# A change to a kernel

A Trainium2 kernel in Tile. Each change is traced through the code before it is run; then its result is given, and at the end why.

## The inputs

From the reference program:

~~~python
kernel_name = 'mk_conv_attn_hybrid_d4_conv_nhwc96_6cbbf9'
~~~

The reference program's inputs, by name, type and shape:

~~~text
x: float32 [4, 64, 64, 96]
L0_conv_W_in: float32 [384, 96]
L0_conv_conv_w: float32 [192, 192, 3, 3]
L0_conv_conv_b: float32 [192]
L0_conv_x_proj_w: float32 [38, 192]
L0_conv_dt_proj_w: float32 [192, 6]
L0_conv_dt_proj_b: float32 [192]
L0_conv_A_logs: float32 [192, 16]
L0_conv_Ds: float32 [192]
L0_conv_W_out: float32 [96, 192]
L1_conv_dw_kernel: float32 [3, 3, 1, 96]
L1_conv_dw_bias: float32 [96]
L1_conv_pw_kernel: float32 [1, 1, 96, 96]
L1_conv_pw_bias: float32 [96]
L1_conv_gamma: float32 [96]
L1_conv_beta: float32 [96]
L1_conv_moving_mean: float32 [96]
L1_conv_moving_var: float32 [96]
L2_attn_Wqkv: float32 [96, 288]
L2_attn_bqkv: float32 [288]
L2_attn_Wff: float32 [96, 96]
L2_attn_bff: float32 [96]
L2_ffn_W1: float32 [384, 96]
L2_ffn_b1: float32 [384]
L2_ffn_W2: float32 [96, 384]
L2_ffn_b2: float32 [96]
L3_attn_w1: float32 [192, 96]
L3_attn_bn1_gamma: float32 [192]
L3_attn_bn1_beta: float32 [192]
L3_attn_bn1_mean: float32 [192]
L3_attn_bn1_var: float32 [192]
L3_attn_r: float32 [192, 192]
L3_attn_i: float32 [192, 192]
L3_attn_rb: float32 [192]
L3_attn_ib: float32 [192]
L3_attn_w2: float32 [96, 192]
L3_attn_bn2_gamma: float32 [96]
L3_attn_bn2_beta: float32 [96]
L3_attn_bn2_mean: float32 [96]
L3_attn_bn2_var: float32 [96]
L3_ffn_W1: float32 [384, 96]
L3_ffn_b1: float32 [384]
L3_ffn_W2: float32 [96, 384]
L3_ffn_b2: float32 [96]
~~~

## The kernel

This version passes the check below.

~~~python
from contextlib import ExitStack
import numpy as np
import concourse.bass as bass
import concourse.tile as tile
from concourse import mybir
from concourse._compat import with_exitstack
F32 = mybir.dt.float32
F16 = mybir.dt.float16
F8 = mybir.dt.float8e5
AF = mybir.ActivationFunctionType
ALU = mybir.AluOpType
PSUM = bass.MemoryType.PSUM
DRAM = bass.MemoryType.DRAM
NB = 4
HW = 64
L = HW * HW
C = 96
DI = 192
NS = 16
NG = DI // 8
RK = 6
BLK = 512
NBLK = L // BLK
RPB = BLK // HW
HID = 384
N1 = 64
def conv_taps():
    return [(1, 1)] + [(y, x) for y in range(3) for x in range(3) if (y, x) != (1, 1)]
def tap_window(ky, kx, r0):
    dy, dx = ky - 1, kx - 1
    ra, rb = max(0, -dy - r0), min(RPB, HW - dy - r0)
    ca, cb = max(0, -dx), min(HW, HW - dx)
    return dy, dx, ra, rb, ca, cb
CH = 1024
NCH = L // CH
@with_exitstack
def layer0(ctx: ExitStack, tc: tile.TileContext, a: dict, x1):
    nc = tc.nc
    cp = ctx.enter_context(tc.tile_pool(name="a_const", bufs=1))
    big = ctx.enter_context(tc.tile_pool(name="a_big", bufs=1))
    wk = ctx.enter_context(tc.tile_pool(name="a_work", bufs=1))
    dr = ctx.enter_context(tc.tile_pool(name="a_dram", bufs=1, space=DRAM))
    ps = ctx.enter_context(tc.tile_pool(name="a_psum", bufs=1, space=PSUM))
    def const(name, shape, src):
        t = cp.tile(shape, F32, tag=name, name=name)
        nc.sync.dma_start(t, src)
        return t
    gavg = const("gavg", [C, C], a["gavg"])
    w_in = const("w_in", [C, 2 * DI], a["w_inT"])
    conv_w = const("conv_w", [C, 2, 9, DI], a["convT"])
    conv_b = const("conv_b", [C, 2], a["conv_b"])
    xproj = const("xproj", [C, 2, RK + 2 * NS], a["xprojT"])
    dt_w = const("dt_w", [RK, DI], a["dt_wT"])
    dt_b = const("dt_b", [C, 2], a["dt_b"])
    w_out = const("w_out", [C, 2, C], a["w_outT"])
    red = const("red", [128, 32], a["red"])
    d4 = const("d4", [C, 2], a["ds"])
    nega = const("nega", [128, NG], a["a_logs"])
    nc.vector.tensor_scalar(d4, d4, 4.0, None, ALU.mult)
    nc.scalar.activation(nega, nega, AF.Exp)
    one = cp.tile([C, 2], F32, tag="one", name="one")
    nc.vector.memset(one[:, 0:1], 1.0)
    nc.vector.memset(one[:, 1:2], -1.0)
    nc.vector.tensor_scalar(nega, nega, -1.0, None, ALU.mult)
    def dram(name, shape):
        return [dr.tile(shape, F32, tag=f"{name}{b}", name=f"{name}{b}") for b in range(NB)]
    delta_s = [dram("delta_s", [DI, L]), dram("deltaT_s", [DI, L])]
    du_s = [dram("du_s", [DI, L]), dram("duT_s", [DI, L])]
    bc_s = [dram("bc_s", [2 * NS, L]), dram("bcT_s", [2 * NS, L])]
    y_s = [dram("y_s", [DI, L]), dram("yT_s", [DI, L])]
    y2_s = dram("y2_s", [DI, L])
    ud_s = dram("ud_s", [DI, L])
    sz_s = dram("sz_s", [DI, L])
    def k2(name, shape=(C, BLK)):
        return wk.tile(list(shape), F32, tag="k2", name=name, bufs=11)
    def k10(name):
        return wk.tile([C, RPB + 2, HW], F32, tag="k10", name=name, bufs=2)
    def pre_psum(name, rows=C, cols=BLK):
        t = ps.tile([128, BLK], F32, tag="pre", name=name, bufs=3)
        return t[:rows, :cols]
    ordered = [False]
    def natural_exp():
        ins = nc.scalar.preload_act_table_set("natural_log_exp_and_others")
        if not ordered[0]:
            tc.keep_in_program_order(ins)
    def turn(src, dst):
        n = src.shape[0]
        yield "short"
        t = wk.tile([C, L], F32, tag="turn", name="turn")
        nc.sync.dma_start(t[:n, :], src)
        for q in range(NCH):
            yield "short"
            o = wk.tile([C, CH], F32, tag="turned", name="turned", bufs=2)
            w = CH // HW
            nc.scalar.copy(
                o[:n, :].rearrange("p (w h) -> p w h", h=HW),
                t[:n, :].rearrange("p (h w) -> p w h", w=HW)[:, q * w : (q + 1) * w, :],
            )
            nc.scalar.dma_start(dst[:, q * CH : (q + 1) * CH], o[:n, :])
    def pre(b):
        x = a["xT"][:, b * L : (b + 1) * L]
        stats = wk.tile([C, NBLK, 6], F32, tag="stats", name="stats")
        for i in range(0, NBLK, 2):
            yield "short"
            for k in (i, i + 1):
                xs = k2("xs")
                nc.sync.dma_start(xs, x[:, k * BLK : (k + 1) * BLK])
                nc.vector.bn_stats(stats[:, k, :], xs)
        yield "short"
        mv = wk.tile([C, 2], F32, tag="mv", name="mv")
        nc.vector.bn_aggr(mv, stats.rearrange("p a b -> p (a b)"))
        gn = wk.tile([C, 4], F32, tag="gn", name="gn", bufs=2)
        pm = pre_psum("pm", C, 1)
        nc.tensor.matmul(pm, lhsT=gavg, rhs=mv[:, 0:1], start=True, stop=True)
        yield "short"
        nc.vector.tensor_copy(gn[:, 2:3], pm)
        nc.vector.tensor_tensor(gn[:, 3:4], mv[:, 0:1], gn[:, 2:3], ALU.subtract)
        nc.vector.tensor_tensor(gn[:, 3:4], gn[:, 3:4], gn[:, 3:4], ALU.mult)
        nc.vector.tensor_tensor(gn[:, 3:4], gn[:, 3:4], mv[:, 1:2], ALU.add)
        pv = pre_psum("pv", C, 1)
        nc.tensor.matmul(pv, lhsT=gavg, rhs=gn[:, 3:4], start=True, stop=True)
        yield "short"
        nc.vector.tensor_scalar(gn[:, 3:4], pv, 1e-5, None, ALU.add)
        yield "long"
        nc.scalar.activation(gn[:, 3:4], gn[:, 3:4], AF.Sqrt)
        natural_exp()
        yield "short"
        nc.vector.reciprocal(gn[:, 0:1], gn[:, 3:4])
        nc.vector.tensor_tensor(gn[:, 1:2], gn[:, 2:3], gn[:, 0:1], ALU.mult)
        nc.vector.tensor_scalar(gn[:, 1:2], gn[:, 1:2], -1.0, None, ALU.mult)
        def rows_of(i):
            r0 = RPB * i
            return r0, max(r0 - 1, 0), min(r0 + RPB + 1, HW)
        def load_x(i):
            _, lo, hi = rows_of(i)
            xb = k10("xb")
            nc.sync.dma_start(
                xb[:, : hi - lo, :], x[:, lo * HW : hi * HW].rearrange("p (r w) -> p r w", w=HW)
            )
            return xb
        nxt = load_x(0)
        late = []
        for i in range(NBLK):
            r0, lo, hi = rows_of(i)
            n = hi - lo
            cols = slice(i * BLK, (i + 1) * BLK)
            def store(dst, src):
                late.append((dst, src))
            def flush():
                for dst, src in late:
                    nc.sync.dma_start(dst, src)
                late.clear()
            yield "short"
            flush()
            xb = nxt
            nc.scalar.activation(
                xb[:, :n, :], xb[:, :n, :], AF.Identity, scale=gn[:, 0:1], bias=gn[:, 1:2]
            )
            if i + 1 < NBLK:
                nxt = load_x(i + 1)
            xp = wk.tile([C, 2, RPB + 2, HW], F32, tag="xp", name="xp")
            parts = ((0, 5), (5, n))
            def project(c):
                ps_ = []
                for ra, rb in parts:
                    p = pre_psum("p_xp", C, (rb - ra) * HW)
                    nc.tensor.matmul(
                        p, lhsT=w_in[:, c * C : (c + 1) * C], rhs=xb[:, ra:rb, :],
                        start=True, stop=True,
                    )
                    ps_.append(p)
                return ps_
            def projected(c, ps_):
                for (ra, rb), p in zip(parts, ps_):
                    nc.scalar.copy(xp[:, c, ra:rb, :], p.rearrange("p (r w) -> p r w", w=HW))
            p0 = project(0)
            yield "short"
            projected(0, p0)
            p1 = project(1)
            yield "short"
            projected(1, p1)
            u = wk.tile([C, 2, BLK], F32, tag="u", name="u", bufs=2)
            def conv(oc):
                p = pre_psum("p_conv")
                pr = p.rearrange("p (r w) -> p r w", w=HW)
                todo = [(t, kc) for t in conv_taps() for kc in range(2)]
                for k, ((ky, kx), kc) in enumerate(todo):
                    dy, dx, ra, rb, ca, cb = tap_window(ky, kx, r0)
                    at = r0 + dy - lo
                    nc.tensor.matmul(
                        pr[:, ra:rb, ca:cb],
                        lhsT=conv_w[:, kc, ky * 3 + kx, oc * C : (oc + 1) * C],
                        rhs=xp[:, kc, at + ra : at + rb, ca + dx : cb + dx],
                        start=(k == 0), stop=(k == len(todo) - 1),
                    )
                return p
            def gate(c):
                p = pre_psum("p_z")
                nc.tensor.matmul(
                    p, lhsT=w_in[:, DI + c * C : DI + (c + 1) * C],
                    rhs=xb[:, r0 - lo : r0 - lo + RPB, :], start=True, stop=True,
                )
                return p
            pc = [conv(0)]
            yield "short"
            pc.append(conv(1))
            yield "short"
            pz = [gate(0)]
            yield "long"
            nc.scalar.activation(u[:, 0, :], pc[0], AF.Silu, bias=conv_b[:, 0:1])
            pz.append(gate(1))
            nc.scalar.activation(u[:, 1, :], pc[1], AF.Silu, bias=conv_b[:, 1:2])
            for c in range(2):
                sz = k2("sz")
                nc.scalar.activation(sz, pz[c], AF.Silu)
                nc.scalar.dma_start(sz_s[b][c * C : (c + 1) * C, cols], sz)
            natural_exp()
            yield "short"
            for c in range(2):
                ud = k2("ud")
                nc.scalar.mul(ud, u[:, c, :], d4[:, c : c + 1])
                nc.scalar.dma_start(ud_s[b][c * C : (c + 1) * C, cols], ud)
            px = pre_psum("p_xd", RK + 2 * NS)
            for c in range(2):
                nc.tensor.matmul(
                    px, lhsT=xproj[:, c, :], rhs=u[:, c, :], start=(c == 0), stop=(c == 1)
                )
            yield "short"
            xd = k2("xd", (RK + 2 * NS, BLK))
            nc.scalar.copy(xd, px)
            nc.scalar.dma_start(bc_s[0][b][:, cols], xd[RK : RK + 2 * NS, :])
            def step(c):
                p = pre_psum("p_dt")
                nc.tensor.matmul(
                    p, lhsT=dt_w[:, c * C : (c + 1) * C], rhs=xd[:RK, :], start=True, stop=True
                )
                return p
            def exponentials(c, p):
                e, r = k2("e"), k2("r")
                nc.scalar.activation(e, p, AF.Abs, bias=dt_b[:, c : c + 1])
                nc.scalar.activation(r, p, AF.Relu, bias=dt_b[:, c : c + 1])
                nc.scalar.activation(e, e, AF.Exp, scale=-1.0)
                return e, r
            def logarithms(e):
                w, lg = k2("w"), k2("lg")
                nc.scalar.activation(w, e, AF.Identity, bias=one[:, 0:1])
                nc.scalar.activation(lg, w, AF.Ln)
                nc.scalar.activation(w, w, AF.Identity, bias=one[:, 1:2])
                return w, lg
            def sums(c, e, r, w, lg):
                rows = slice(c * C, (c + 1) * C)
                nc.gpsimd.tensor_tensor(w, w, e, ALU.subtract)
                nc.gpsimd.tensor_tensor(r, r, lg, ALU.add)
                yield "short"
                nc.gpsimd.tensor_tensor(r, r, w, ALU.subtract)
                store(delta_s[0][b][rows, cols], r)
                du = k2("du")
                nc.gpsimd.tensor_tensor(du, r, u[:, c, :], ALU.mult)
                store(du_s[0][b][rows, cols], du)
            pd = step(0)
            yield "short"
            e0, r0_ = exponentials(0, pd)
            pd = step(1)
            yield "short"
            w0, lg0 = logarithms(e0)
            yield "short"
            e1, r1 = exponentials(1, pd)
            for k in sums(0, e0, r0_, w0, lg0):
                yield k
                flush()
                w1, lg1 = logarithms(e1)
            yield "short"
            flush()
            for k in sums(1, e1, r1, w1, lg1):
                yield k
        yield "short"
        flush()
    def turns(b):
        yield from turn(bc_s[0][b], bc_s[1][b])
        for c in range(2):
            rows = slice(c * C, (c + 1) * C)
            yield from turn(delta_s[0][b][rows, :], delta_s[1][b][rows, :])
            yield from turn(du_s[0][b][rows, :], du_s[1][b][rows, :])
    def turn_back(b):
        for c in range(2):
            rows = slice(c * C, (c + 1) * C)
            yield from turn(y_s[1][b][rows, :], y2_s[b][rows, :])
    def post(b):
        def load(i, c):
            rows, cols = slice(c * C, (c + 1) * C), slice(i * BLK, (i + 1) * BLK)
            ts = []
            for name, src in (("y_in", y_s[0]), ("u_in", ud_s), ("y2_in", y2_s), ("sz_in", sz_s)):
                t = k2(name)
                nc.sync.dma_start(t, src[b][rows, cols])
                ts.append(t)
            return ts
        yield "short"
        held = load(0, 0)
        for i in range(NBLK):
            cols = slice(i * BLK, (i + 1) * BLK)
            p = pre_psum("p_out")
            for c in range(2):
                yield "short"
                y, u, y2, sz = held
                if (i, c) != (NBLK - 1, 1):
                    held = load(i + c, 1 - c)
                nc.gpsimd.tensor_tensor(y, y, u, ALU.add)
                nc.gpsimd.tensor_tensor(y, y, y2, ALU.add)
                yield "short"
                nc.gpsimd.tensor_tensor(y, y, sz, ALU.mult)
                nc.tensor.matmul(p, lhsT=w_out[:, c, :], rhs=y, start=(c == 0), stop=(c == 1))
            xr = k2("xr")
            nc.sync.dma_start(xr, a["xT"][:, b * L + i * BLK : b * L + (i + 1) * BLK])
            yield "short"
            nc.vector.tensor_tensor(xr, p, xr, ALU.add)
            nc.scalar.activation(xr, xr, AF.Relu)
            nc.scalar.dma_start(x1[b][:, cols], xr)
    def chunk(q):
        return slice(q * CH, (q + 1) * CH)
    halves = [(b, o) for b in range(NB) for o in ((0, 1) if b < NB - 1 else (1, 0))]
    phases = [(b, g, o) for b, o in halves for g in range(NG)]
    N = len(phases)
    dls, Bs, Ss, reps, pys = {}, {}, {}, {}, {}
    def load_delta(n, q):
        if n < N:
            b, g, o = phases[n]
            t = dls[n, q] = big.tile([128, CH], F32, tag="dl", name="dl", bufs=6)
            nc.sync.dma_start(
                t, delta_s[o][b][g * 8 : g * 8 + 8, chunk(q)].unsqueeze(0).broadcast_to([NS, 8, CH])
            )
    def load_du(n, q):
        if n < N:
            b, g, o = phases[n]
            t = Bs[n, q] = big.tile([128, CH], F32, tag="B", name="B", bufs=8)
            nc.sync.dma_start(
                t, du_s[o][b][g * 8 : g * 8 + 8, chunk(q)].unsqueeze(0).broadcast_to([NS, 8, CH])
            )
    def load_rep(h, k, q):
        if h < len(halves):
            b, o = halves[h]
            t = reps[h, k, q] = big.tile([128, CH], F32, tag=f"rep{k}", name=f"rep{k}", bufs=NCH)
            nc.sync.dma_start(
                t,
                bc_s[o][b][k * NS : (k + 1) * NS, chunk(q)].unsqueeze(1).broadcast_to([NS, 8, CH]),
            )
    def times_b(n, q):
        if n < N:
            nc.gpsimd.tensor_tensor(Bs[n, q], Bs[n, q], reps[n // NG, 0, q], ALU.mult)
    def times_c(n, q):
        if n >= 0:
            nc.gpsimd.tensor_tensor(Ss[n, q], Ss[n, q], reps[n // NG, 1, q], ALU.mult)
    def decay(n, q):
        if n < N:
            pa = ps.tile([128, CH], F32, tag="pa", name="pa", bufs=2)
            g = phases[n][1]
            nc.scalar.activation(pa, dls[n, q], AF.Exp, scale=nega[:, g : g + 1])
            return pa
    def reduce(n, q):
        if n < 0:
            return
        if q % 2 == 1:
            pys[n, q // 2] = ps.tile([128, BLK], F32, tag="py", name="py")
        py = pys[n, q // 2]
        for k in range(2):
            at = 32 * (2 * (q % 2) + k)
            nc.tensor.matmul(
                py[at : at + 32, :], lhsT=red, rhs=Ss[n, q][:, k * BLK : (k + 1) * BLK],
                start=True, stop=True,
            )
    def result(n, half):
        if n < 0:
            return
        b, g, o = phases[n]
        ys = wk.tile([128, BLK], F32, tag="ys", name="ys", bufs=2)
        nc.scalar.copy(ys, pys.pop((n, half)))
        for j in range(4):
            i = 4 * half + j
            nc.scalar.dma_start(
                y_s[o][b][g * 8 : g * 8 + 8, i * BLK : (i + 1) * BLK], ys[32 * j : 32 * j + 8, :]
            )
    aside = []
    first = []
    def piece(long=True):
        while aside:
            if not first:
                first.append(next(aside[0], None))
            if first[0] == "long" and not long:
                return False
            if first.pop() is not None:
                first.append(next(aside[0], None))
                return True
            aside.pop(0)
        return False
    def surroundings(h):
        b, o = halves[h]
        if h % 2 == 0:
            if h == 0:
                yield from turns(0)
            if b > 0:
                yield from turn_back(b - 1)
                yield from post(b - 1)
            if b + 1 < NB:
                yield from pre(b + 1)
                yield from turns(b + 1)
        elif b + 1 == NB:
            yield from turn_back(b)
    for _ in pre(0):
        pass
    for q in range(NCH):
        load_rep(0, 0, q)
        load_du(0, q)
        load_delta(0, q)
        times_b(0, q)
    for q in range(NCH):
        load_rep(0, 1, q)
        load_du(1, q)
    with tc.manual_schedule():
        ordered[0] = True
        pa = decay(0, 0)
        last = {}
        for n in range(N + 1):
            h = n // NG
            end = n == N
            for q in range(NCH):
                if q == 0:
                    load_du(n + 1, 3) if n > 0 else None
                if q < 2:
                    load_delta(n + 1, q)
                if n % NG == 0 and n > 0 and q > 0:
                    load_rep(h, 1, q - 1)
                later = decay(n, q + 1) if q < 3 else decay(n, 2)
                if q == 0:
                    times_c(n - 1, 0)
                times_b(n + 1, q)
                if q == 0:
                    result(n - 1, 1)
                if q < 2:
                    reduce(n - 1, 1 - q)
                if q == 2:
                    result(n - 1, 0)
                if end:
                    continue
                s = Ss[n, q] = big.tile([128, CH], F32, tag="S", name="S", bufs=6)
                nc.vector.tensor_tensor_scan(
                    s, pa, Bs[n, q], Ss[n, q - 1][:, CH - 1 : CH] if q else 0.0, ALU.mult, ALU.add
                )
                if q < 3:
                    pa = later
                last[0] = later
            if end:
                break
            if n % NG == 0 and n > 0:
                load_rep(h, 1, 3)
            if n % NG == 1:
                aside.append(surroundings(h))
            for k, q in enumerate(reversed(range(NCH))):
                if k < 2:
                    load_delta(n + 1, 2 + k)
                if k > 0:
                    load_du(n + 2, k - 1)
                if n % NG == NG - 2:
                    load_rep(h + 1, 0, k)
                if k == 1:
                    pa, later = later, decay(n, 1)
                elif k == 2:
                    pa, later = later, decay(n, 0)
                elif k == 3:
                    pa, later = later, decay(n + 1, 0)
                R = Bs[n, q]
                nc.vector.tensor_tensor_scan(
                    R[:, ::-1], pa[:, ::-1], R[:, ::-1],
                    Bs[n, q + 1][:, 0:1] if k else 0.0, ALU.mult, ALU.add,
                )
                nc.vector.tensor_tensor(Ss[n, q], Ss[n, q], R, ALU.add)
                if k > 0:
                    times_c(n, q + 1)
                if k > 1:
                    reduce(n, q + 2)
                for _ in range(2 if k == 0 else 1):
                    piece(long=k == 0)
            pa = later
        while piece():
            pass
    ordered[0] = False
    for _ in post(NB - 1):
        pass
@with_exitstack
def layers123(ctx: ExitStack, tc: tile.TileContext, a: dict, x1, out):
    nc = tc.nc
    cp = ctx.enter_context(tc.tile_pool(name="b_const", bufs=1))
    big = ctx.enter_context(tc.tile_pool(name="b_big", bufs=2))
    setup = ExitStack()
    tmp = setup.enter_context(tc.tile_pool(name="b_setup", bufs=4))
    ps = ctx.enter_context(tc.tile_pool(name="b_psum", bufs=6, space=PSUM))
    def psum(name, rows=128, cols=BLK, tag="mm", bufs=6):
        return ps.tile([128, BLK], F32, tag=tag, name=name, bufs=bufs)[:rows, :cols]
    turn = [0]
    def evacuate(dst, src, relu=False):
        turn[0] ^= 1
        if turn[0]:
            nc.scalar.activation(dst, src, AF.Relu if relu else AF.Copy)
        elif relu:
            nc.vector.tensor_scalar(dst, src, 0.0, None, ALU.max)
        else:
            nc.vector.tensor_copy(dst, src)
    def const(name, shape, src):
        t = cp.tile(shape, F32, tag=name, name=name)
        nc.sync.dma_start(t, src)
        return t
    def scratch(name, shape):
        return tmp.tile(shape, F32, tag="w_tmp", name=name)
    ident = const("ident", [128, 128], a["ident"])
    mean_w = const("mean_w", [C, C], a["mean_w"])
    head_mask = const("head_mask", [C, C], a["head_mask"])
    dft1 = const("dft1", [128, 2, N1], a["dft1"])
    idft1 = const("idft1", [128, 2, N1], a["idft1"])
    def rsqrt(t, eps):
        nc.vector.tensor_scalar(t, t, eps, None, ALU.add)
        nc.scalar.activation(t, t, AF.Sqrt)
        nc.vector.reciprocal(t, t)
    pw = const("pw", [C, C], a["pw"])
    dw = const("dw", [C, 9], a["dw"])
    l1v = const("l1v", [C, 6], a["l1v"])
    taps = cp.tile([C, 9, C], F32, tag="taps", name="taps")
    for t in range(9):
        nc.vector.tensor_scalar(taps[:, t, :], pw, dw[:, t : t + 1], None, ALU.mult)
    l1s = cp.tile([C, 2], F32, tag="l1s", name="l1s")
    nc.vector.tensor_copy(l1s[:, 0:1], l1v[:, 5:6])
    rsqrt(l1s[:, 0:1], 1e-3)
    nc.vector.tensor_tensor(l1s[:, 0:1], l1s[:, 0:1], l1v[:, 2:3], ALU.mult)
    p = psum("p_dwb", C, 1)
    nc.tensor.matmul(p, lhsT=pw, rhs=l1v[:, 0:1], start=True, stop=True)
    nc.vector.tensor_tensor(l1s[:, 1:2], p, l1v[:, 1:2], ALU.add)
    nc.vector.tensor_tensor(l1s[:, 1:2], l1s[:, 1:2], l1v[:, 4:5], ALU.subtract)
    nc.vector.tensor_tensor(l1s[:, 1:2], l1s[:, 1:2], l1s[:, 0:1], ALU.mult)
    nc.vector.tensor_tensor(l1s[:, 1:2], l1s[:, 1:2], l1v[:, 3:4], ALU.add)
    wk_a = const("wk_a", [C + 1, C], a["wk_a"])
    wv_a = const("wv_a", [C + 1, C], a["wv_a"])
    wqT = const("wqT", [C, C], a["wqT"])
    bq = const("bq", [C, 1], a["bq"])
    wff = const("wff", [C, C], a["wff"])
    bff = const("bff", [C, 1], a["bff"])
    def quantised(name, shape, src):
        t = scratch(name + "_f", shape)
        nc.sync.dma_start(t, src)
        q = cp.tile(shape, F8, tag=name, name=name)
        nc.vector.tensor_copy(q, t, saturate=False)
        return q
    def ffn_weights(n):
        w1 = quantised(f"w1_{n}", [C, HID], a[f"{n}_W1T"])
        w2 = quantised(f"w2_{n}", [128, 3, C], a[f"{n}_W2T"])
        biases = []
        for k, shape in (("b1", [128, 3]), ("b2", [C, 1])):
            q = quantised(f"{k}q_{n}", shape, a[f"{n}_{k}"])
            t = cp.tile(shape, F32, tag=f"{k}_{n}", name=f"{k}_{n}")
            nc.vector.tensor_copy(t, q)
            biases.append(t)
        return w1, w2, *biases
    ffn2 = ffn_weights("L2")
    ffn3 = ffn_weights("L3")
    w1s = cp.tile([C + 1, DI], F32, tag="w1s", name="w1s")
    bn1 = {k: scratch(f"bn1_{k}", [C + 1, DI]) for k in ("gamma", "beta", "mean", "var")}
    for k, t in bn1.items():
        nc.sync.dma_start(t, a[f"bn1_{k}"].broadcast_to([C + 1, DI]))
    nc.sync.dma_start(w1s[0:C, :], a["w1T"])
    rsqrt(bn1["var"], 1e-5)
    nc.vector.tensor_tensor(bn1["gamma"], bn1["gamma"], bn1["var"], ALU.mult)
    nc.vector.tensor_tensor(w1s[0:C, :], w1s[0:C, :], bn1["gamma"][0:C, :], ALU.mult)
    nc.vector.tensor_tensor(bn1["mean"], bn1["mean"], bn1["gamma"], ALU.mult)
    nc.vector.tensor_tensor(bn1["beta"], bn1["beta"], bn1["mean"], ALU.subtract)
    nc.vector.tensor_copy(w1s[C : C + 1, :], bn1["beta"][C : C + 1, :])
    filt = cp.tile([128, DI], F32, tag="filt", name="filt")
    nc.sync.dma_start(filt[0:N1, :], a["rd"].broadcast_to([N1, DI]))
    nc.sync.dma_start(filt[N1:128, :], a["idg"].broadcast_to([N1, DI]))
    imp = cp.tile([128, DI], F32, tag="imp", name="imp")
    nc.vector.memset(imp, 0.0)
    nc.sync.dma_start(imp[0:1, :], a["rb"])
    nc.sync.dma_start(imp[N1 : N1 + 1, :], a["ib"])
    nc.vector.tensor_scalar(imp, imp, float(N1), None, ALU.mult)
    w2a = const("w2a", [128, C], a["w2T"][0:128, :])
    w2b = const("w2b", [N1, C], a["w2T"][128:DI, :])
    bn2 = const("bn2", [C, 4], a["bn2"])
    s2 = cp.tile([C, 2], F32, tag="s2", name="s2")
    nc.vector.tensor_copy(s2[:, 0:1], bn2[:, 3:4])
    rsqrt(s2[:, 0:1], 1e-5)
    nc.vector.tensor_tensor(s2[:, 0:1], s2[:, 0:1], bn2[:, 0:1], ALU.mult)
    nc.vector.tensor_tensor(s2[:, 1:2], bn2[:, 2:3], s2[:, 0:1], ALU.mult)
    nc.vector.tensor_tensor(s2[:, 1:2], bn2[:, 1:2], s2[:, 1:2], ALU.subtract)
    setup.close()
    wk = ctx.enter_context(tc.tile_pool(name="b_work", bufs=2))
    def blk(i):
        return slice(i * BLK, (i + 1) * BLK)
    def b16(name):
        return big.tile([128, L], F32, tag="b16", name=name, bufs=2)
    def layer1(b, t):
        x = b16("x1")
        for h in range(2):
            nc.sync.dma_start(x[:C, h * L // 2 : (h + 1) * L // 2], x1[b][:, h * L // 2 : (h + 1) * L // 2])
        x3 = x[:C, :].rearrange("p (r w) -> p r w", w=HW)
        for i in range(NBLK):
            r0 = i * RPB
            p = psum("p_l1", C)
            p3 = p.rearrange("p (r w) -> p r w", w=HW)
            for k, (ky, kx) in enumerate(conv_taps()):
                dy, dx, ra, rb, ca, cb = tap_window(ky, kx, r0)
                nc.tensor.matmul(
                    p3[:, ra:rb, ca:cb], lhsT=taps[:, ky * 3 + kx, :],
                    rhs=x3[:, r0 + dy + ra : r0 + dy + rb, ca + dx : cb + dx],
                    start=(k == 0), stop=(k == 8),
                )
            nc.scalar.activation(t[:, blk(i)], p, AF.Identity, scale=l1s[:, 0:1], bias=l1s[:, 1:2])
    def layernorm(t, dst):
        xc = dst if dst.dtype == F32 else b16("xc")[:C, :]
        for h in range(2):
            half = range(h * NBLK // 2, (h + 1) * NBLK // 2)
            pv = psum("p_var", 128, 16, tag="acc", bufs=2)
            for i in half:
                pm = psum("p_mean", C)
                nc.tensor.matmul(pm, lhsT=mean_w, rhs=t[:, blk(i)], start=True, stop=True)
                nc.vector.tensor_tensor(xc[:, blk(i)], t[:, blk(i)], pm, ALU.subtract)
                sq = wk.tile([C, BLK], F32, tag="sq", name="sq")
                nc.scalar.activation(sq, xc[:, blk(i)], AF.Square)
                for j in range(4):
                    k = (i - half[0]) * 4 + j
                    nc.tensor.matmul(
                        pv[:, k : k + 1], lhsT=sq[:, j * 128 : (j + 1) * 128],
                        rhs=mean_w[:, 0:1], start=True, stop=True,
                    )
            rs = wk.tile([128, 16], F32, tag="rs", name="rs")
            nc.vector.tensor_scalar(rs, pv, 1e-5, None, ALU.add)
            nc.scalar.activation(rs, rs, AF.Sqrt)
            nc.vector.reciprocal(rs, rs)
            for i in half:
                pr = psum("p_rstd", C)
                for j in range(4):
                    k = (i - half[0]) * 4 + j
                    nc.tensor.matmul(
                        pr[:, j * 128 : (j + 1) * 128],
                        lhsT=rs[:, k : k + 1].broadcast_to([128, C]), rhs=ident,
                        start=True, stop=True,
                    )
                if dst.dtype == F32:
                    nc.vector.tensor_tensor(dst[:, blk(i)], xc[:, blk(i)], pr, ALU.mult)
                else:
                    nc.vector.tensor_tensor(
                        dst[:, blk(i)], xc[:, blk(i)], pr, ALU.mult, saturate=False
                    )
    def attention(t):
        ln = b16("ln_a")[:C, :]
        layernorm(t, ln)
        pg = psum("p_gram", C + 1, C + 1, tag="acc", bufs=2)
        for i in range(NBLK):
            pt = psum("p_tok", 128, 4 * C).rearrange("p (j c) -> p j c", c=C)
            for j in range(4):
                at = i * BLK + j * 128
                nc.tensor.transpose(pt[:, j, :], ln[:, at : at + 128], ident[:C, :C])
            lt = wk.tile([128, 4, C + 1], F32, tag="lt", name="lt")
            nc.gpsimd.memset(lt[:, :, C : C + 1], 1.0)
            evacuate(lt[:, :, 0:C], pt)
            for j in range(4):
                nc.tensor.matmul(
                    pg, lhsT=lt[:, j, :], rhs=lt[:, j, :],
                    start=(i == 0 and j == 0), stop=(i == NBLK - 1 and j == 3),
                )
        def small(name, rows, cols=C):
            return wk.tile([rows, cols], F32, tag="at", name=name, bufs=4)
        def product(name, rows, lhsT, rhs):
            p = psum("p_" + name, rows, C)
            nc.tensor.matmul(p, lhsT=lhsT, rhs=rhs, start=True, stop=True)
            return p
        gram = small("gram", C + 1, C + 1)
        nc.vector.tensor_copy(gram, pg)
        gk = small("gk", C + 1)
        nc.vector.tensor_copy(gk, product("gk", C + 1, gram, wk_a))
        vk = small("vk", C)
        nc.vector.tensor_tensor(vk, product("vk", C, wv_a, gk), head_mask, ALU.mult)
        kvw = small("kvw", C)
        nc.vector.tensor_copy(kvw, product("kvw", C, vk, wff))
        m = small("m", C)
        nc.vector.tensor_copy(m, product("m", C, wqT, kvw))
        bias = wk.tile([C, 1], F32, tag="at_bias", name="at_bias")
        pb = psum("p_bias", C, 1)
        nc.tensor.matmul(pb, lhsT=kvw, rhs=bq, start=True, stop=True)
        nc.vector.tensor_tensor(bias, pb, bff, ALU.add)
        for i in range(NBLK):
            p = psum("p_att", C)
            nc.tensor.matmul(p, lhsT=m, rhs=ln[:, blk(i)], start=True, stop=True)
            nc.vector.scalar_tensor_tensor(
                t[:, blk(i)], p, bias, t[:, blk(i)], ALU.add, ALU.add
            )
    def feed_forward(t, weights, done=None):
        w1, w2, b1, b2 = weights
        q = wk.tile([C, L], F8, tag="q8", name="q8", bufs=1)
        layernorm(t, q)
        for i in range(NBLK):
            y = wk.tile([128, 3, BLK], F16, tag="y16", name="y16")
            for j in range(3):
                p = psum("p_f1")
                nc.tensor.matmul(
                    p, lhsT=w1[:, j * 128 : (j + 1) * 128], rhs=q[:, blk(i)],
                    start=True, stop=True,
                )
                nc.scalar.copy(y[:, j, :], p)
                nc.vector.tensor_scalar(y[:, j, :], y[:, j, :], b1[:, j : j + 1], None, ALU.add)
            h = wk.tile([128, 3, BLK], F8, tag="h8", name="h8")
            nc.vector.tensor_scalar(h, y, 0.0, None, ALU.max, saturate=False)
            p = psum("p_f2", C)
            for j in range(3):
                nc.tensor.matmul(
                    p, lhsT=w2[:, j, :], rhs=h[:, j, :], start=(j == 0), stop=(j == 2)
                )
            z = wk.tile([C, BLK], F16, tag="z16", name="z16")
            nc.scalar.copy(z, p)
            nc.vector.tensor_scalar(z, z, b2, None, ALU.add)
            nc.vector.tensor_tensor(t[:, blk(i)], t[:, blk(i)], z, ALU.add)
            if done is not None:
                done(i)
    def spectral(t):
        ln = b16("ln_s")
        nc.gpsimd.memset(ln[C : C + 1, :], 1.0)
        layernorm(t, ln[:C, :])
        ln3 = ln[: C + 1, :].rearrange("p (n1 n2) -> p n1 n2", n2=N1)
        zs = []
        for hc in range(3):
            hs = slice(hc * N1, (hc + 1) * N1)
            hb = big.tile([128, N1, N1], F32, tag="hb", name="hb", bufs=2)
            for n0 in range(0, N1, 8):
                p = psum("p_h").rearrange("p (n h) -> p n h", h=N1)
                for j in range(8):
                    for half in (0, N1):
                        nc.tensor.matmul(
                            p[half : half + N1, j, :], lhsT=ln3[:, :, n0 + j], rhs=w1s[:, hs],
                            start=True, stop=True,
                        )
                nc.vector.scalar_tensor_tensor(
                    hb[:, n0 : n0 + 8, :], p, 0.0,
                    filt[:, hs].unsqueeze(1).broadcast_to([128, 8, N1]), ALU.max, ALU.mult,
                )
            nc.vector.tensor_tensor(hb[:, 0, :], hb[:, 0, :], imp[:, hs], ALU.add)
            z = big.tile([128, N1, N1], F32, tag="z", name="z", bufs=3)
            for h0 in range(0, N1, 8):
                p = psum("p_dft1").rearrange("p (h k) -> p h k", k=N1)
                for j in range(8):
                    for ri in range(2):
                        nc.tensor.matmul(
                            p[ri * N1 : (ri + 1) * N1, j, :], lhsT=hb[:, :, h0 + j],
                            rhs=dft1[:, ri, :], start=True, stop=True,
                        )
                evacuate(z[:, :, h0 : h0 + 8], p.rearrange("p h k -> p k h"))
            zs.append(z)
        os_ = [
            big.tile([128, N1, C // 2], F32, tag="hb", name=f"o{k}", bufs=2) for k in range(2)
        ]
        for k0 in range(0, N1, 4):
            if k0 % 8 == 0:
                tw = wk.tile([128, 8, 128], F32, tag="tw", name="tw")
                nc.sync.dma_start(tw, a["dft2"][:, k0 : k0 + 8, :])
            pa = psum("p_dft2a").rearrange("p (k m) -> p k m", m=128)
            pb = psum("p_dft2b", N1).rearrange("p (k m) -> p k m", m=128)
            for j in range(4):
                for hc, dst in enumerate((pa[0:N1], pa[N1:128], pb)):
                    nc.tensor.matmul(
                        dst[:, j, :], lhsT=zs[hc][:, k0 + j, :], rhs=tw[:, k0 % 8 + j, :],
                        start=True, stop=True,
                    )
            ya = wk.tile([128, 4, 128], F32, tag="ya", name="ya")
            yb = wk.tile([N1, 4, 128], F32, tag="yb", name="yb")
            evacuate(ya, pa, relu=True)
            evacuate(yb, pb, relu=True)
            po = psum("p_o", 128, 4 * C).rearrange("p (k c) -> p k c", c=C)
            for j in range(4):
                nc.tensor.matmul(po[:, j, :], lhsT=ya[:, j, :], rhs=w2a, start=True, stop=False)
                nc.tensor.matmul(po[:, j, :], lhsT=yb[:, j, :], rhs=w2b, start=False, stop=True)
            for k in range(2):
                evacuate(os_[k][:, k0 : k0 + 4, :], po[:, :, k * C // 2 : (k + 1) * C // 2])
        vs = [big.tile([128, N1 // 2, C], F32, tag="z", name=f"v{k}", bufs=3) for k in range(2)]
        for c0 in range(0, C, 8):
            p = psum("p_idft1").rearrange("p (c n) -> p c n", n=N1)
            for j in range(8):
                c = c0 + j
                for ri in range(2):
                    nc.tensor.matmul(
                        p[ri * N1 : (ri + 1) * N1, j, :],
                        lhsT=os_[c // (C // 2)][:, :, c % (C // 2)],
                        rhs=idft1[:, ri, :], start=True, stop=True,
                    )
            for k in range(2):
                evacuate(
                    vs[k][:, :, c0 : c0 + 8],
                    p[:, :, k * N1 // 2 : (k + 1) * N1 // 2].rearrange("p c n -> p n c"),
                )
        t3 = t.rearrange("p (n1 n2) -> p n2 n1", n2=N1)
        for n0 in range(0, N1, 8):
            tw = wk.tile([128, 8, N1], F32, tag="itw", name="itw")
            nc.sync.dma_start(tw, a["idft2"][:, n0 : n0 + 8, :])
            p = psum("p_idft2", C).rearrange("p (n m) -> p n m", m=N1)
            for j in range(8):
                n = n0 + j
                nc.tensor.matmul(
                    p[:, j, :], lhsT=vs[n // (N1 // 2)][:, n % (N1 // 2), :], rhs=tw[:, j, :],
                    start=True, stop=True,
                )
            o = wk.tile([C, 8, N1], F32, tag="o_bn", name="o_bn")
            nc.scalar.activation(o, p, AF.Identity, scale=s2[:, 0:1], bias=s2[:, 1:2])
            nc.vector.tensor_tensor(
                t3[:, n0 : n0 + 8, :], t3[:, n0 : n0 + 8, :], o, ALU.add
            )
    for b in range(NB):
        t = big.tile([C, L], F32, tag="t", name="t", bufs=2)
        layer1(b, t)
        attention(t)
        feed_forward(t, ffn2)
        spectral(t)
        def store(i):
            nc.sync.dma_start(out[:, b * L + i * BLK : b * L + (i + 1) * BLK], t[:, blk(i)])
        feed_forward(t, ffn3, store)
def kernel_body(tc: tile.TileContext, a: dict, out):
    with tc.tile_pool(name="x1", bufs=1, space=DRAM) as dr:
        x1 = [dr.tile([C, L], F32, tag=f"x1_{b}", name=f"x1_{b}") for b in range(NB)]
        layer0(tc, a, x1)
        layers123(tc, a, x1, out)
def host_layout(i):
    f = lambda v: np.ascontiguousarray(v)
    cols = lambda v, n: f(v.reshape(n, -1).T)
    o = {}
    o["xT"] = f(i["x"].reshape(NB * L, C).T)
    o["w_inT"] = f(i["L0_conv_W_in"].T)
    w = i["L0_conv_conv_w"].reshape(DI, 2, C, 9)
    o["convT"] = f(w.transpose(2, 1, 3, 0))
    o["conv_b"] = cols(i["L0_conv_conv_b"], 2)
    o["xprojT"] = f(i["L0_conv_x_proj_w"].reshape(RK + 2 * NS, 2, C).transpose(2, 1, 0))
    o["dt_wT"] = f(i["L0_conv_dt_proj_w"].T)
    o["dt_b"] = cols(i["L0_conv_dt_proj_b"], 2)
    o["a_logs"] = f(i["L0_conv_A_logs"].reshape(NG, 8, NS).transpose(2, 1, 0).reshape(128, NG))
    o["ds"] = cols(i["L0_conv_Ds"], 2)
    o["w_outT"] = f(i["L0_conv_W_out"].reshape(C, 2, C).transpose(2, 1, 0))
    ch = np.arange(C) // 3
    o["gavg"] = (ch[:, None] == ch[None, :]).astype(np.float32) / np.float32(3)
    o["red"] = (np.arange(128)[:, None] % 8 == np.arange(32)[None, :]).astype(np.float32)
    o["ident"] = np.eye(128, dtype=np.float32)
    o["mean_w"] = np.full((C, C), 1.0 / C, np.float32)
    head = np.arange(C) // 16
    o["head_mask"] = (head[:, None] == head[None, :]).astype(np.float32) * np.float32(16**-0.5)
    o["pw"] = f(i["L1_conv_pw_kernel"].reshape(C, C))
    o["dw"] = f(i["L1_conv_dw_kernel"].reshape(9, C).T)
    o["l1v"] = f(
        np.stack(
            [i["L1_conv_" + k] for k in ("dw_bias", "pw_bias", "gamma", "beta", "moving_mean", "moving_var")],
            axis=1,
        )
    )
    w, v = i["L2_attn_Wqkv"], i["L2_attn_bqkv"]
    o["wk_a"] = f(np.concatenate([w[:, C : 2 * C], v[None, C : 2 * C]]))
    o["wv_a"] = f(np.concatenate([w[:, 2 * C :], v[None, 2 * C :]]))
    o["wqT"] = f(w[:, :C].T)
    o["bq"] = f(v[:C].reshape(C, 1))
    o["wff"] = f(i["L2_attn_Wff"])
    o["bff"] = f(i["L2_attn_bff"].reshape(C, 1))
    for n in ("L2", "L3"):
        o[f"{n}_W1T"] = f(i[f"{n}_ffn_W1"].T)
        o[f"{n}_W2T"] = f(i[f"{n}_ffn_W2"].reshape(C, 3, 128).transpose(2, 1, 0))
        o[f"{n}_b1"] = cols(i[f"{n}_ffn_b1"], 3)
        o[f"{n}_b2"] = f(i[f"{n}_ffn_b2"].reshape(C, 1))
    for k in ("gamma", "beta", "mean", "var"):
        o[f"bn1_{k}"] = f(i[f"L3_attn_bn1_{k}"].reshape(1, DI))
    o["w1T"] = f(i["L3_attn_w1"].T)
    o["rd"] = f(np.diagonal(i["L3_attn_r"]).reshape(1, DI))
    o["idg"] = f(np.diagonal(i["L3_attn_i"]).reshape(1, DI))
    o["rb"] = f(i["L3_attn_rb"].reshape(1, DI))
    o["ib"] = f(i["L3_attn_ib"].reshape(1, DI))
    o["w2T"] = f(i["L3_attn_w2"].T)
    o["bn2"] = f(np.stack([i["L3_attn_bn2_" + k] for k in ("gamma", "beta", "mean", "var")], axis=1))
    n = np.arange(N1)
    turn = lambda k: np.exp(2j * np.pi * (k % L) / L)
    def pairs(m, axis):
        return f(
            np.concatenate(
                [np.concatenate([m.real, m.imag], axis), np.concatenate([-m.imag, m.real], axis)]
            ).astype(np.float32)
        )
    e = turn(L // N1 * n[:, None] * n[None, :])
    o["dft1"] = pairs(e.conj()[:, None, :], 1)
    o["idft1"] = pairs(e[:, None, :], 1)
    m = turn(n[:, None, None] * (n[None, :, None] + N1 * n[None, None, :])) / N1
    o["dft2"] = pairs(m.conj(), 2)
    m = turn(n[:, None, None] * (N1 * n[None, None, :] + n[None, :, None])) / N1
    o["idft2"] = f(np.concatenate([m.real, -m.imag]).astype(np.float32))
    return o
def kernel(**inputs):
    import concourse.bacc as bacc
    from concourse.bass_utils import run_bass_kernel_spmd
    nc = bacc.Bacc("TRN2", target_bir_lowering=False, num_devices=1)
    arrays, args = {}, {}
    for name, v in host_layout({k: np.asarray(v) for k, v in inputs.items()}).items():
        arrays[f"in_{name}"] = v
        args[name] = nc.dram_tensor(
            f"in_{name}", v.shape, mybir.dt.from_np(v.dtype), kind="ExternalInput"
        ).ap()
    out = nc.dram_tensor("out_0", (C, NB * L), F32, kind="ExternalOutput").ap()
    with tile.TileContext(nc) as tc:
        kernel_body(tc, args, out)
    r = run_bass_kernel_spmd(nc, [arrays], core_ids=[0])
    return np.ascontiguousarray(np.asarray(r.results[0]["out_0"]).T).reshape(NB, HW, HW, C)
~~~

## The check

Each version is built for the chip and then run in the instruction-level simulator with its race detector on. The run must end, and the outputs must be finite and agree with the reference within bounds. A version can fail by a data race, a semaphore race, a deadlock, NaN or inf, wrong values, a read of memory that it has not written, or a refusal by the build. The simulator fills memory that was never written with NaN and refuses most reads of bytes that still belong to an earlier tile. Tile gives a tile its slot at its first write; tiles of one tag take their slots in the order in which the code first writes them, while other ready work may be reordered; a deadlock over slots is found when the kernel is built. The race detector takes semaphore waits and drains, with what follows from them, as order. Queue order serves between TensorE's matmuls and transposes, except in the row-tile case below; on another engine it does not order a compute instruction's write after an earlier compute instruction's read, whatever the distance. It also counts as data races, when nothing orders them, two engines on one PSUM bank and 32-partition quadrant, reads included; two matmuls from different row tiles of one tiling mode into one bank and quadrant; and two Pool instructions in which different Q7 cores both read or both write the same 16 partitions, the cores being counted from each operand's start partition. A wait on an engine's compute instruction covers its earlier compute instructions. Most reads of SBUF or PSUM bytes last written under another tensor's name are refused, padding included.

## Change 1, to the kernel above

~~~diff
--- before.py
+++ after.py
@@ -85,7 +85,7 @@
             tc.keep_in_program_order(ins)
     def turn(src, dst):
         n = src.shape[0]
-        yield "short"
+        yield "load"
         t = wk.tile([C, L], F32, tag="turn", name="turn")
         nc.sync.dma_start(t[:n, :], src)
         for q in range(NCH):
@@ -100,12 +100,14 @@
     def pre(b):
         x = a["xT"][:, b * L : (b + 1) * L]
         stats = wk.tile([C, NBLK, 6], F32, tag="stats", name="stats")
-        for i in range(0, NBLK, 2):
-            yield "short"
-            for k in (i, i + 1):
-                xs = k2("xs")
-                nc.sync.dma_start(xs, x[:, k * BLK : (k + 1) * BLK])
-                nc.vector.bn_stats(stats[:, k, :], xs)
+        held = []
+        for i in range(NBLK + 2):
+            yield "sum"
+            if i >= 2:
+                nc.vector.bn_stats(stats[:, i - 2, :], held[i - 2])
+            if i < NBLK:
+                held.append(k2("xs"))
+                nc.sync.dma_start(held[i], x[:, i * BLK : (i + 1) * BLK])
         yield "short"
         mv = wk.tile([C, 2], F32, tag="mv", name="mv")
         nc.vector.bn_aggr(mv, stats.rearrange("p a b -> p (a b)"))
@@ -182,9 +184,12 @@
             u = wk.tile([C, 2, BLK], F32, tag="u", name="u", bufs=2)
             def conv(oc):
                 p = pre_psum("p_conv")
+                pc.append(p)
                 pr = p.rearrange("p (r w) -> p r w", w=HW)
                 todo = [(t, kc) for t in conv_taps() for kc in range(2)]
                 for k, ((ky, kx), kc) in enumerate(todo):
+                    if k % 3 == 0:
+                        yield "matmul"
                     dy, dx, ra, rb, ca, cb = tap_window(ky, kx, r0)
                     at = r0 + dy - lo
                     nc.tensor.matmul(
@@ -193,7 +198,6 @@
                         rhs=xp[:, kc, at + ra : at + rb, ca + dx : cb + dx],
                         start=(k == 0), stop=(k == len(todo) - 1),
                     )
-                return p
             def gate(c):
                 p = pre_psum("p_z")
                 nc.tensor.matmul(
@@ -201,10 +205,10 @@
                     rhs=xb[:, r0 - lo : r0 - lo + RPB, :], start=True, stop=True,
                 )
                 return p
-            pc = [conv(0)]
-            yield "short"
-            pc.append(conv(1))
-            yield "short"
+            pc = []
+            yield from conv(0)
+            yield from conv(1)
+            yield "matmul"
             pz = [gate(0)]
             yield "long"
             nc.scalar.activation(u[:, 0, :], pc[0], AF.Silu, bias=conv_b[:, 0:1])
@@ -251,7 +255,7 @@
                 rows = slice(c * C, (c + 1) * C)
                 nc.gpsimd.tensor_tensor(w, w, e, ALU.subtract)
                 nc.gpsimd.tensor_tensor(r, r, lg, ALU.add)
-                yield "short"
+                yield "sum"
                 nc.gpsimd.tensor_tensor(r, r, w, ALU.subtract)
                 store(delta_s[0][b][rows, cols], r)
                 du = k2("du")
@@ -265,15 +269,14 @@
             w0, lg0 = logarithms(e0)
             yield "short"
             e1, r1 = exponentials(1, pd)
-            for k in sums(0, e0, r0_, w0, lg0):
-                yield k
-                flush()
-                w1, lg1 = logarithms(e1)
+            yield from sums(0, e0, r0_, w0, lg0)
             yield "short"
             flush()
-            for k in sums(1, e1, r1, w1, lg1):
-                yield k
-        yield "short"
+            w1, lg1 = logarithms(e1)
+            yield "sum"
+            flush()
+            yield from sums(1, e1, r1, w1, lg1)
+        yield "sum"
         flush()
     def turns(b):
         yield from turn(bc_s[0][b], bc_s[1][b])
@@ -294,19 +297,19 @@
                 nc.sync.dma_start(t, src[b][rows, cols])
                 ts.append(t)
             return ts
-        yield "short"
+        yield "load"
         held = load(0, 0)
         for i in range(NBLK):
             cols = slice(i * BLK, (i + 1) * BLK)
             p = pre_psum("p_out")
             for c in range(2):
-                yield "short"
+                yield "sum"
                 y, u, y2, sz = held
                 if (i, c) != (NBLK - 1, 1):
                     held = load(i + c, 1 - c)
                 nc.gpsimd.tensor_tensor(y, y, u, ALU.add)
                 nc.gpsimd.tensor_tensor(y, y, y2, ALU.add)
-                yield "short"
+                yield "sum"
                 nc.gpsimd.tensor_tensor(y, y, sz, ALU.mult)
                 nc.tensor.matmul(p, lhsT=w_out[:, c, :], rhs=y, start=(c == 0), stop=(c == 1))
             xr = k2("xr")
@@ -320,7 +323,7 @@
     halves = [(b, o) for b in range(NB) for o in ((0, 1) if b < NB - 1 else (1, 0))]
     phases = [(b, g, o) for b, o in halves for g in range(NG)]
     N = len(phases)
-    dls, Bs, Ss, reps, pys = {}, {}, {}, {}, {}
+    dls, Bs, Ss, reps, pys, yss = {}, {}, {}, {}, {}, {}
     def load_delta(n, q):
         if n < N:
             b, g, o = phases[n]
@@ -368,29 +371,33 @@
                 start=True, stop=True,
             )
     def result(n, half):
+        if n >= 0:
+            ys = yss[n, half] = wk.tile([128, BLK], F32, tag="ys", name="ys", bufs=2)
+            nc.scalar.copy(ys, pys.pop((n, half)))
+    def store_result(n, half):
         if n < 0:
             return
         b, g, o = phases[n]
-        ys = wk.tile([128, BLK], F32, tag="ys", name="ys", bufs=2)
-        nc.scalar.copy(ys, pys.pop((n, half)))
+        ys = yss.pop((n, half))
         for j in range(4):
             i = 4 * half + j
-            nc.scalar.dma_start(
+            nc.sync.dma_start(
                 y_s[o][b][g * 8 : g * 8 + 8, i * BLK : (i + 1) * BLK], ys[32 * j : 32 * j + 8, :]
             )
     aside = []
     first = []
-    def piece(long=True):
+    def pieces(**most):
         while aside:
             if not first:
                 first.append(next(aside[0], None))
-            if first[0] == "long" and not long:
-                return False
-            if first.pop() is not None:
+            if first[0] is None:
+                first.pop()
+                aside.pop(0); print("done at", phases[len(Ss)//4-1] if Ss else None, len(Ss)//4-1)
+            elif most.get(first[0], 0) == 0:
+                return
+            else:
+                most[first.pop()] -= 1
                 first.append(next(aside[0], None))
-                return True
-            aside.pop(0)
-        return False
     def surroundings(h):
         b, o = halves[h]
         if h % 2 == 0:
@@ -417,7 +424,6 @@
     with tc.manual_schedule():
         ordered[0] = True
         pa = decay(0, 0)
-        last = {}
         for n in range(N + 1):
             h = n // NG
             end = n == N
@@ -434,6 +440,10 @@
                 times_b(n + 1, q)
                 if q == 0:
                     result(n - 1, 1)
+                if q == 1:
+                    store_result(n - 1, 1)
+                if q == 3:
+                    store_result(n - 1, 0)
                 if q < 2:
                     reduce(n - 1, 1 - q)
                 if q == 2:
@@ -446,7 +456,7 @@
                 )
                 if q < 3:
                     pa = later
-                last[0] = later
+                pieces(matmul=1, load=1)
             if end:
                 break
             if n % NG == 0 and n > 0:
@@ -466,21 +476,25 @@
                     pa, later = later, decay(n, 0)
                 elif k == 3:
                     pa, later = later, decay(n + 1, 0)
-                R = Bs[n, q]
                 nc.vector.tensor_tensor_scan(
-                    R[:, ::-1], pa[:, ::-1], R[:, ::-1],
-                    Bs[n, q + 1][:, 0:1] if k else 0.0, ALU.mult, ALU.add,
-                )
-                nc.vector.tensor_tensor(Ss[n, q], Ss[n, q], R, ALU.add)
+                    pa[:, ::-1], pa[:, ::-1], Bs[n, q][:, ::-1],
+                    edge if k else 0.0, ALU.mult, ALU.add,
+                )
+                if k < 3:
+                    edge = wk.tile([128, 1], F32, tag="edge", name="edge", bufs=2)
+                    nc.vector.tensor_copy(edge, pa[:, 0:1])
+                nc.vector.tensor_tensor(Ss[n, q], Ss[n, q], pa, ALU.add)
                 if k > 0:
                     times_c(n, q + 1)
                 if k > 1:
                     reduce(n, q + 2)
-                for _ in range(2 if k == 0 else 1):
-                    piece(long=k == 0)
+                if k == 0:
+                    pieces(matmul=1, sum=1, load=1, short=2, long=1)
+                else:
+                    pieces(matmul=1, sum=1, load=1, short=1)
             pa = later
-        while piece():
-            pass
+        while aside:
+            pieces(matmul=9, sum=9, load=9, short=9, long=9)
     ordered[0] = False
     for _ in post(NB - 1):
         pass
~~~

### Trace

1. The diff, hunk by hunk.
- `turn`: the first token becomes "load".
- `pre` stats: ten "sum" tokens, `held` list, tag "k2".
- `conv`: becomes a generator that appends to `pc` and yields "matmul" every three matmuls; tag "pre".
- `sums`, `w1, lg1`, `flush`: tokens and order change; tag "k2".
- `post`: tokens become "load" and "sum".
- `result` is split: an ACT copy into "ys", then `store_result` on the sync queue at q 1 and 3.
- `piece` becomes `pieces(**most)` with a budget per kind and a print; a call is added after each forward scan.
- Backward scan: writes into `pa` (PSUM) instead of `Bs`; new tag "edge", 2 slots of [128, 1].
- The unused `last` is removed.

2. Backward scan, operands. `pa[:, ::-1], pa[:, ::-1], Bs[n, q][:, ::-1], edge if k else 0.0`: one PSUM tensor input, one SBUF tensor, an SBUF scalar, fp32 PSUM output. The Trainium skill allows VectorE one PSUM tensor input and 4-byte PSUM writes. All operands start at partition 0. Output and data0 are the same pattern, so each element is read before its own position is written. The add into `Ss` has only `pa` in PSUM.

3. Is `pa` the right chunk, and is its old value still needed? Forward q=2 leaves `pa` = decay(n,3). At q=3, `later` = decay(n,2) and `pa` is not replaced. Backward k=0 uses decay(n,3) for q=3 and overwrites it; nobody reads that decay again. At k=1, `pa` = decay(n,2) and decay(n,1) takes the slot just used, after the k=0 scan, edge copy and add, all written earlier. k=2 uses decay(n,1), k=3 uses decay(n,0), and `later` = decay(n+1,0) ends as the next `pa`. Two slots of two banks suffice: 4 banks, plus 3 "pre" and 1 "py", make 8. The forward q=3 read followed by the in-place write is a same-engine write after read on one tile, which Tile tracks.

4. `edge`. At k=0 it copies `pa[:, 0:1]`, the last state of the reversed scan of chunk 3, and k=1 starts chunk 2 from it. Written at k=0,1,2, read at k=1,2,3. The third tile reuses the slot last read by the k=1 scan, which precedes its copy. The value equals the old `Bs[n, q + 1][:, 0:1]`.

5. "B" slots. `load_du(n + 2, 0)` at k=1 is the ninth tile for 8 slots. The last read of `Bs[n, 3]` used to be the k=1 scan; now it is the k=0 scan, which is earlier. `Bs[n,2]` is free after k=1 and `Bs[n,1]` after k=2, matching loads at k=2 and k=3. `load_du(n+1, 3)` at the next q=0 follows k=3. The wait only becomes easier.

6. "ys" and the sync queue. For n: q=0 copies half 1, q=1 stores it, q=2 copies half 0, q=3 stores it. Two slots hold that. The store waits for the ACT copy, which waits for reduce(n-1,3) and (n-1,2), issued in the previous trip's k=2 and k=3. At q=1 with n%24==0, `load_rep(h,1,0)` precedes it and for its slot waits at most for the times_c calls of phase n-1, all issued by q=0. Every wait of the sync queue points backwards in the program, so no cycle. At n=N, the store lines precede `if end: continue`, so the last phase's halves are stored.

7. Do the side pieces still write DRAM before the main loop reads it? A read emitted first would meet unwritten bytes. Per phase there are four calls with matmul 1, load 1, then k=0 with short 2, long 1, sum 1, then three with short 1, sum 1. The tightest is h=4: `halves` ends (3,1),(3,0), so `turns(3)` is needed for h=6, at n=144, whose reps and du are loaded at n=142. Start: n=97, k=0, called phase 0.
- turn_back: phase 0 k0 load, s, s; k1 s; k2 s, load; k3 s. Phase 1 k0 s, s; k1 s, then post's load and first sum.
- post: four sums per block, the short joining the fourth: block 0 ends at phase 2 k0, block 7 at phase 9 k0.
- pre stats: ten sums, phase 9 k1 to phase 11 k2; the group norm's sqrt "long" falls at phase 12 k0.
- Block 0: shorts at phase 12 k1 to k3, with the first matmul token at k3; tokens 2–9 in phase 13; 10–13 in phase 14's forward loop; long at phase 14 k0. Then two shorts at k0, one each at k1, k2, k3 (a sum with the last); phase 15 k0 short and sum, k1 sum and the next block's first short, k2 short, k3 short and matmul. The period is 3 phases.
- Block 7's long is at phase 35; pre's last flush at phase 36 k2, n=133.

8. `turns(3)`: bc begins at phase 36 k2 and ends at 37 k0; delta and du for c=0 end in phase 38; c=1 by about phase 41, n=138. That is before 142. h=2 starts at 49 and ends near 90, with pre(2) done by 85, before 94. h=0 has turns(0) done by about n=5, against 22; pre(1) by about 33, against 46. turn_back(2) and post(2) start at 145. turn_back(3) starts at n=169, after y_s[1][3]'s last store at n=168. The queue never overlaps the next entry.

9. `conv` as a generator. `pc = []` is set before `yield from conv(0)`, so the closure finds it. Tiles are first written in the order pc0, pc1, pz0, pz1; pz1's gate is emitted after the Silu that reads pc0, so 3 "pre" slots work. Other matmuls between chunks go to py's bank, so the accumulation bits of the open group stay. `r0`, `lo`, `xp` do not change while the generator is suspended.

10. `k2` with 11 slots. One block writes sz, sz, ud, ud, xd, e0, r0, w0, lg0, e1, r1, du0, w1, lg1, du1. du0 needs sz0's slot, w1 sz1's, lg1 ud0's, du1 ud1's: all stored earlier from the scalar queue. Next block's ud0 needs at the latest r0's slot, which the flush before `w1, lg1 = logarithms(e1)` stores; its r0 and e1-side tiles need r1, du0 and du1, stored at the latest by the next block's first flush. `held` keeps at most three xs in use; bn_stats covers 0 to 7 over i = 2 to 9.

11. `pieces`: a finished generator gives None, is popped, and the print indexes `phases[len(Ss)//4-1]`, valid from -1 to N-1. The final `while aside` loop progresses on every call. The print is a leftover, harmless to results. SBUF grows only by the two edge slots, and the sum, near 198 KiB, stays about 10 KiB below 208.

12. No suspicion led to a failure. The riskiest access is the reversed in-place scan in PSUM, closed by `pa, later = later, decay(n, 1)` coming after the k=0 reads and by `edge` being copied before that slot is reused. Next is the pacing of `turns(3)`, which has about four phases to spare. The forecast is a pass.

Verdict before the run: it passes the check (chance of passing: 88 in 100).

### Result

The version passed the check.

## Why change 1 passed

A near version produced NaN or inf:

~~~text
NonfiniteError: bcT_s3_126 has 131072 nan elements, 100%
~~~

From that version to this one:

~~~diff
--- before.py
+++ after.py
@@ -86,5 +86,5 @@
     def turn(src, dst):
         n = src.shape[0]
-        yield "short"
+        yield "load"
         t = wk.tile([C, L], F32, tag="turn", name="turn")
         nc.sync.dma_start(t[:n, :], src)
@@ -103,5 +103,5 @@
         held = []
         for i in range(NBLK + 2):
-            yield "short"
+            yield "sum"
             if i >= 2:
                 nc.vector.bn_stats(stats[:, i - 2, :], held[i - 2])
@@ -256,5 +256,5 @@
                 nc.gpsimd.tensor_tensor(w, w, e, ALU.subtract)
                 nc.gpsimd.tensor_tensor(r, r, lg, ALU.add)
-                yield "short"
+                yield "sum"
                 nc.gpsimd.tensor_tensor(r, r, w, ALU.subtract)
                 store(delta_s[0][b][rows, cols], r)
@@ -270,13 +270,12 @@
             yield "short"
             e1, r1 = exponentials(1, pd)
-            for k in sums(0, e0, r0_, w0, lg0):
-                yield k
-                flush()
-                w1, lg1 = logarithms(e1)
+            yield from sums(0, e0, r0_, w0, lg0)
             yield "short"
             flush()
-            for k in sums(1, e1, r1, w1, lg1):
-                yield k
-        yield "short"
+            w1, lg1 = logarithms(e1)
+            yield "sum"
+            flush()
+            yield from sums(1, e1, r1, w1, lg1)
+        yield "sum"
         flush()
     def turns(b):
@@ -299,5 +298,5 @@
                 ts.append(t)
             return ts
-        yield "short"
+        yield "load"
         held = load(0, 0)
         for i in range(NBLK):
@@ -305,5 +304,5 @@
             p = pre_psum("p_out")
             for c in range(2):
-                yield "short"
+                yield "sum"
                 y, u, y2, sz = held
                 if (i, c) != (NBLK - 1, 1):
@@ -311,5 +310,5 @@
                 nc.gpsimd.tensor_tensor(y, y, u, ALU.add)
                 nc.gpsimd.tensor_tensor(y, y, y2, ALU.add)
-                yield "short"
+                yield "sum"
                 nc.gpsimd.tensor_tensor(y, y, sz, ALU.mult)
                 nc.tensor.matmul(p, lhsT=w_out[:, c, :], rhs=y, start=(c == 0), stop=(c == 1))
@@ -458,5 +457,5 @@
                 if q < 3:
                     pa = later
-                pieces(matmul=1)
+                pieces(matmul=1, load=1)
             if end:
                 break
@@ -491,10 +490,10 @@
                     reduce(n, q + 2)
                 if k == 0:
-                    pieces(matmul=1, short=2, long=1)
+                    pieces(matmul=1, sum=1, load=1, short=2, long=1)
                 else:
-                    pieces(matmul=1, short=1)
+                    pieces(matmul=1, sum=1, load=1, short=1)
             pa = later
         while aside:
-            pieces(matmul=9, short=9, long=9)
+            pieces(matmul=9, sum=9, load=9, short=9, long=9)
     ordered[0] = False
     for _ in post(NB - 1):
~~~

The change rations side work by token kind, so it could most easily break by arriving late. `halves` puts (3, 1) before (3, 0), so `load_rep(h + 1, 0, k)` at n=142 needs all of `turns(3)`'s first transpose. Separate budgets in `pieces(matmul=1, sum=1, load=1, short=2, long=1)` and its sibling keep it on time: a block of `pre(3)` takes 3 phases, the last flush falls at n=133, and the bc turn ends at n=134.

The near version had shorts in place of the sums and loads, five a phase, with each block needing 11 of them plus 13 matmul tokens and a long that passes only at k=0. By hand count, turn_back, post and the group norm take about 13 phases and each block 4. At that pace the entry of h=2, begun at n=49, ends only at n=98 (k=2), so the entry of h=4 waits behind it and starts at k=3 of that phase. Block 7's long then falls at n=142 (k=0), the last flush at n=143 (k=2), and the turn's load at k=3. All four `load_rep(h + 1, 0, k)` calls of n=142 are emitted before any turned chunk is stored. The message fits: `bcT_s3_126` has 131072 NaN elements, 100%, which is 16 × 8 × 1024, one whole `load_rep` read. The deciding rule comes from the code, that program order fixes what a DRAM read finds, and from the checker's NaN fill.

On a chip. No chip run of this version is shown, and a pass in the simulator leaves that open.

The trace in hindsight. The forecast was right. Step 7, with step 8, decided it: a three-phase block period puts `turns(3)`'s end before n=142, and a recount agrees (bc ends at n=134, the last du turn at n=137, against "about phase 41, n=138"). Step 10 is false in one clause: "its r0 and e1-side tiles need r1, du0 and du1". All the stored ones are flushed earlier, so the conclusion stands. The result settles the doubts about the in-place PSUM scan, `edge` and the queue order only for the checker. No step rested on left-out lines.

To carry over. When side work is interleaved under per-call budgets, count its tokens against the phase where its DRAM output is first read, checking the batch whose direction order is reversed.
